# A change to a kernel

A Trainium2 kernel in raw Bass. Each change is traced through the code before it is run; then its result is given, and at the end why.

## The inputs

From the reference program:

~~~python
kernel_name = 'mk_vit_tower_d1_tok_img1024_r4_7b8331'
~~~

The reference program's inputs, by name, type and shape:

~~~text
x: float32 [8, 512, 256, 4]
L0_tok_weight: float32 [256, 4]
L0_tok_weighted_sum: float32 [256, 256]
L0_attn_qkv_w: float32 [768, 256]
L0_attn_qkv_b: float32 [768]
L0_attn_out_w: float32 [256, 256]
L0_attn_out_b: float32 [256]
L0_ffn_Wg: float32 [256, 8]
L0_ffn_bg: float32 [8]
L0_ffn_W1: float32 [8, 256, 1024]
L0_ffn_b1: float32 [8, 1024]
L0_ffn_W2: float32 [8, 1024, 256]
L0_ffn_b2: float32 [8, 256]
~~~

## The kernel

This version passes the check below. Parts that the changes do not touch are left out, as marked.

~~~python
from contextlib import ExitStack
import concourse.bass as bass
from concourse import mybir
F32 = mybir.dt.float32
F32R = mybir.dt.float32r
F16 = mybir.dt.float16
I32 = mybir.dt.int32
ALU = mybir.AluOpType
ACT = mybir.ActivationFunctionType
AX = mybir.AxisListType
P = 128
BATCHES = 8
TOKENS = 512
TT = TOKENS // P
D = 256
DK = D // P
TAPS = 4
XK = D * TAPS // P
HEADS = 16
HD = D // HEADS
GROUPS = HEADS // 4
QKV = 3 * D
EXPERTS = 8
HIDDEN = 1024
# ... lines 25 to 31 stand in the diff
SCORE_SCALE = HD ** -0.5
ONE_BITS = 127 << 23
EXPONENT = 0x7F800000
RSQRT_GUESS = 0x5F3759DF
TOP = 2.0 ** 14
FLOOR = 2.0 ** -40
def attention_order():
# ... lines 39 to 48 stand in the diff
        steps.append((first + PACE * (2 * u + 3) + 0.1, "weigh", u))
    for g in range(GROUPS):
        steps += [(first + PACE * (8 * (g + 1) + 1) + 0.15, "out_copy", g),
                  (first + PACE * (8 * (g + 1) + 3) + 0.2, "out_turn", g)]
# ... lines 53 to 59 stand in the diff
    return steps
PACE = 0.67
MIX = [1.2, 2.7, 4.2, 5.7]
PIECES = 4
def bodies():
    attention = attention_order()
# ... lines 66 to 78 stand in the diff
                while waiting:
                    order.append(waiting.pop(0)[1:])
                if hand and c == CHUNKS:
                    order.append(("hand_x", 0))
            if c >= LAG:
                order.append(("f2", c - LAG))
                if (c - LAG) % HM == HM - 1:
# ... lines 86 to 101 stand in the diff
        self.sem, self.per_batch = sem, per_batch
    def at(self, batch, count):
        return batch * self.per_batch + count
def wait(eng, signal, batch, count):
    value = signal.at(batch, count)
    if not (isinstance(value, int) and value <= 0):
        eng.wait_ge(signal.sem, value)
class Chain:
    def __init__(self, sem):
        self.sem, self.per_batch, self.count = sem, None, 0
# ... lines 112 to 115 left out
    def link(self, eng, ins):
        ins.then_inc(self.sem, 1)
        self.count += 1
        base = 0 if self.per_batch is None else self.batch * self.per_batch
        eng.wait_ge(self.sem, base + self.count)
def build(nc, x_t, mix_w, mix_sum_t, qkv_w_t, qkv_b, out_w_t, out_b, gate_w, gate_b, w1, b1_t, w2, b2,
# ... lines 122 to 125 left out
    with ExitStack() as ctx:
        def sb(name, shape, dt=F32):
            return ctx.enter_context(nc.sbuf_tensor(name, shape, dt))
        def bank(name):
            return ctx.enter_context(nc.psum_tensor(name, [P, 512], F32))
        def sem(name):
            return ctx.enter_context(nc.semaphore(name))
        def signal(name, per_batch):
            return Signal(sem(name), per_batch)
        ident = sb("ident", [P, P])
# ... lines 136 to 138 left out
        outw = sb("outw", [P, 2, DK, D], F32R)
        qkvb = sb("qkvb", [P, QKV])
        outb = sb("outb", [P, D])
        gatew = sb("gatew", [P, DK, EXPERTS])
        gateb = sb("gateb", [P, EXPERTS])
        b2sb = sb("b2sb", [EXPERTS, D])
        b1raw = sb("b1raw", [P, EXPERTS, HM])
# ... lines 146 to 148 left out
        unscale = sb("unscale", [P, EXPERTS])
        raw = sb("raw", [P, 4096])
        w1s = [sb(f"w1s{i}", [P, 2, DK, HIDDEN], F16) for i in range(2)]
        w2s = [sb(f"w2s{i}", [P, 2, HM, D], F16) for i in range(2)]
# ... lines 153 to 160 stand in the diff
        stack = sb("stack", [P, 2, HEADS, 4, HD], F16)
        qt = sb("qt", [P, HEADS // 2, TOKENS], F16)
        kt = sb("kt", [P, HEADS // 2, TOKENS], F16)
        v1 = sb("v1", [P, TT, HEADS, 2, HD])
# ... lines 165 to 170 stand in the diff
        mean = sb("mean", [P, TT])
        var = sb("var", [P, TT])
        gap = sb("gap", [P, TT])
        ss = sb("ss", [P, TT, 2 * HEADS])
        y1 = sb("y1", [P, TT * 2 * HEADS])
# ... lines 176 to 187 stand in the diff
        gw = sb("gw", [P, TT, EXPERTS])
        gs = sb("gs", [P, TT])
        accn = sb("accn", [P, TT, D])
# ... lines 191 to 194 left out
        mx = sb("mx", [P, 3])
# ... lines 196 to 200 left out
        bank_s = [bank(f"bank_s{i}") for i in range(2)]
        bank_m = bank("bank_m")
        bank_o = bank("bank_o")
# ... lines 204 to 209 stand in the diff
        proj_in = sem("proj_in")
# ... lines 211 to 217 stand in the diff
        scale_v = Chain(sem("scale_v"))
        parts_hi = sem("parts_hi")
        parts_lo = sem("parts_lo")
# ... lines 221 to 229 left out
        ln1_turned = signal("ln1_turned", TT)
        ln1_hi = signal("ln1_hi", TT)
        ln1_lo = signal("ln1_lo", TT)
# ... lines 233 to 242 stand in the diff
        exped = signal("exped", 4 * UNITS)
        weighed = signal("weighed", UNITS)
        o_out = signal("o_out", GROUPS)
        o_turned = signal("o_turned", GROUPS)
        att_out = signal("att_out", GROUPS)
        att_turned = signal("att_turned", TT)
        att_hi = signal("att_hi", TT)
        att_lo = signal("att_lo", TT)
        projected = signal("projected", TT)
        h2_out = signal("h2_out", TT)
        ln2_out = signal("ln2_out", TT)
        ln2_turned = signal("ln2_turned", TT)
        ln2_wide = signal("ln2_wide", 2 * TT)
        ln2_lo = signal("ln2_lo", TT)
        gated = signal("gated", TT)
        logit = signal("logit", 1)
# ... lines 259 to 261 left out
        gt_out = signal("gt_out", 1)
        b2_done = signal("b2_done", 2)
        att_v = Chain(sem("att_v"))
        accn_ready = signal("accn_ready", 2)
# ... lines 266 to 271 left out
        gate_unscaled = signal("gate_unscaled", EXPERTS)
        acc_done = signal("acc_done", EXPERTS * TT)
        stored = signal("stored", 16)
# ... lines 275 to 280 stand in the diff
            cut = slice(1024 * quarter, 1024 * (quarter + 1))
            return (w[:, part].rearrange("p k n -> p (k n)")[:, cut],
                    raw[:, 2048 * half:2048 * (half + 1)][:, cut], scl[:, half:half + 1])
# ... lines 284 to 302 left out
        def _(sp):
            def load_x(b, tiles):
                for t in tiles:
                    wait(sp, x_lo, b, 2 * (t - 1))
                    wait(sp, x_hi, b, 2 * (t - 1))
                    sp.dma_start(xraw[t % 2][:], x_t[b * TT + t]).then_inc(x_in[t % 2].sem, 16)
            sp.dma_start(sums, mix_sum_t.rearrange("(k p) o -> p k o", p=P)).then_inc(mix_in, 16)
            sp.dma_start(taps, mix_w.partition_broadcast(P)).then_inc(mix_in, 16)
# ... lines 311 to 316 left out
            for dst, src in ((ident, unit), (qkvb, qkv_b.partition_broadcast(P)), (cos, rope_cos), (sin, rope_sin),
                             (outb, out_b.partition_broadcast(P)), (gatew, gate_w.rearrange("(k p) e -> p k e", p=P)),
                             (gateb, gate_b.partition_broadcast(P)), (b1raw, b1_t), (b2sb, b2)):
                sp.dma_start(dst[:], src).then_inc(consts_in, 16)
# ... lines 321 to 333 stand in the diff
                sp.dma_start(w1_parts[e], w1s[e % 2][:]).then_inc(parts_out[e % 2], 16)
                sp.dma_start(w2_parts[e], w2s[e % 2][:]).then_inc(parts_out[e % 2], 16)
            def load_expert(b, e):
                s = e % 2
                wait(sp, z_ready, b, HM * (e - 1))
                sp.dma_start(w1s[s][:], w1_parts[e]).then_inc(w1_in[s].sem, 16)
                wait(sp, f2_done, b, HM * (e - 1))
                sp.dma_start(w2s[s][:], w2_parts[e]).then_inc(w2_in[s].sem, 16)
            def store(b):
                wait(sp, acc_done, b, EXPERTS * TT)
                sp.dma_start(out[b].rearrange("(t p) d -> p t d", p=P), acc[:]).then_inc(stored.sem, 16)
# ... lines 345 to 376 left out
            sp.wait_ge(stored.sem, 16 * BATCHES)
        @block.gpsimd
        def _(pool):
            def steps(stage, n, fb, ab):
                if stage == "f1":
                    wait(pool, h_hi, fb, 2 * (n + 1))
# ... lines 383 to 392 stand in the diff
                    pool.tensor_tensor(resid[:], resid[:], outb[:].unsqueeze(1).broadcast_to([P, TT, D]),
                                       ALU.add).then_inc(resid_biased.sem, 1)
            pool.memset(v1[:, :, :, 1, :], 1.0).then_inc(pool_consts, 1)
            pool.wait_ge(consts_in, 16 * 9)
            pool.tensor_copy(ident16[:], ident[:]).then_inc(pool_consts, 1)
            run(pool, steps)
        @block.scalar
        def _(act):
            def copy(out_ap, in_ap):
                return act.activation(out_ap, in_ap, ACT.Copy)
            for i in range(2):
                act.wait_ge(mix_made, i + 1)
                copy(flat_mix[0][:, half_mix[i]], made[:, half_mix[i]]).then_inc(set_hi, 1)
            def split_x(b, t):
                wait(act, x_in[t % 2], b, 16 * (t // 2 + 1))
                for half in range(2):
                    wait(act, x_used, b, 2 * (t - 1) + half + 1)
                    copy(xh[:, half_x[half]], xraw[t % 2][:, half_x[half]]).then_inc(x_hi.sem, 1)
            def steps(stage, n, fb, ab):
                if stage == "split":
                    split_x(ab, n)
                elif stage == "projections":
                    act.wait_ge(proj_in, 32)
                    copy(qkvw[:, 0].rearrange("p k n -> p (k n)"), raw_qkv).then_inc(set_hi, 1)
# ... lines 417 to 435 stand in the diff
                        wait(act, weighed, ab, u - 1)
                    for j in range(2):
                        wait(act, scored, ab, 2 * n + j + 1)
                        act.activation(probs[u % 2][:, 2 * half + j, :], score_bank(2 * n + j, fb is None)[:, :], ACT.Exp,
                                       scale=SCORE_SCALE).then_inc(exped.sem, 1)
                elif stage == "out_copy":
                    wait(act, weighed, ab, 4 * (n + 1))
                    wait(act, o_turned, ab, n)
# ... lines 444 to 465 stand in the diff
                    wait(act, h_lo, fb, n - 1)
                    act.activation(h32[n % 2][:], bank_h[n % 2][:, :], ACT.Relu,
                                   bias=b1s[:, e, m:m + 1]).then_inc(h_hi.sem, 1)
                    wait(act, f2_done, fb, n - HBUFS + 1)
                    act.activation(hh[n % HBUFS][:], bank_h[n % 2][:, :], ACT.Relu,
                                   bias=b1s[:, e, m:m + 1]).then_inc(h_hi.sem, 1)
                elif stage == "parts":
                    e, p = divmod(n, PIECES)
                    act.wait_ge(scales, e + 1)
                    if e >= 2 and p == 0:
                        act.wait_ge(parts_out[e % 2], 32 * (e // 2))
                        wait(act, z_ready, 0, HM * (e - 1))
                    if e >= 2 and p == PIECES // 2:
                        wait(act, f2_done, 0, HM * (e - 1))
                    high, cut, scale = piece(n, 0)
                    act.activation(high, cut, ACT.Copy, scale=scale).then_inc(parts_hi, 1)
            run(act, steps)
        @block.tensor
        def _(pe):
            def parts(out_ap, high, low, w, lo_w, start=True, stop=True):
                n = len(high)
                for k in range(n):
                    pe.matmul(out_ap, high[k], w[k], start=start and k == 0, stop=False, skip_group_check=True)
                    pe.matmul(out_ap, high[k], lo_w[k], start=False, stop=False, skip_group_check=True)
# ... lines 490 to 498 stand in the diff
                    wait(pe, mixed_out, ab, 2 * (n - 1))
                    if n == 0 and fb is None:
                        pe.wait_ge(set_lo, 2)
                    if n < 2:
                        wait(pe, accn_ready, ab, 0)
                    for half in range(2):
# ... lines 505 to 507 left out
                        last = parts(bank_s[n % 2][:, 0:D], [xh[:, k, :] for k in ks], [xl[:, k, :] for k in ks],
                                     [mix[:, 0, k, :] for k in ks], [mix[:, 1, k, :] for k in ks],
                                     start=half == 0, stop=half == 1)
# ... lines 511 to 522 stand in the diff
                    wait(pe, mixed_out, ab, 2 * TT)
# ... lines 524 to 550 stand in the diff
                        wait(pe, qt_out, ab, TT)
                        wait(pe, kt_out, ab, TT)
                    for j in range(2):
                        h = 4 * g + 2 * half + j
                        lo = 64 * j
                        wait(pe, exped, ab, 2 * n + j - (3 if fb is None else 1))
                        pe.matmul(score_bank(2 * n + j, fb is None)[:, :], kt[lo:lo + 64, h // 2, tile * P:(tile + 1) * P],
                                  qt[lo:lo + 64, h // 2, :], start=True, stop=True).then_inc(scored.sem, 1)
                elif stage == "weigh":
                    g, tile = divmod(n, TT)
                    wait(pe, exped, ab, 4 * (n + 1))
                    if n == 0:
                        wait(pe, qkv_out, ab, 2 * TT)
                        wait(pe, logit, ab, 0)
                    if tile == 0:
                        wait(pe, o_out, ab, g)
                    for j in range(4):
                        h = 4 * g + j
                        last = pe.matmul(bank_o[32 * j:32 * j + 32, :],
                                         v1[:, tile, h, :, :].rearrange("p s d -> p (s d)"),
                                         probs[n % 2][:, j, :], start=(tile == 0), stop=(tile == TT - 1),
                                         skip_group_check=True)
                    last.then_inc(weighed.sem, 1)
                elif stage == "out_turn":
                    wait(pe, o_out, ab, n + 1)
                    wait(pe, att_out, ab, n)
                    wait(pe, ln1_lo, ab, TT)
                    for t in range(TT):
                        last = pe.transpose(turn_ps[:, t, :], osb[:, t * P:(t + 1) * P], ident[:])
# ... lines 580 to 607 stand in the diff
                    wait(pe, gweight, ab, 1)
                    wait(pe, ln2_wide, ab, 2 * TT)
                    for t in range(TT):
                        last = pe.transpose(bank_m[0:EXPERTS, t * P:(t + 1) * P], wg[:, t, :], ident[:])
                    last.then_inc(gturned.sem, 1)
                elif stage == "bias2":
                    wait(pe, gt_out, ab, 1)
                    wait(pe, h2_out, ab, TT)
                    for t in range(TT):
                        last = pe.matmul(bank_s[t // 2][:, t % 2 * D:(t % 2 + 1) * D], wt[:, t * P:(t + 1) * P],
# ... lines 618 to 620 left out
                elif stage == "f1":
# ... lines 622 to 630 left out
                    for k in range(DK):
                        for wp, xp in ((0, 0), (0, 1), (1, 0)):
                            last = pe.matmul(bank_h[n % 2][:, :], w[:, wp, k, m * P:(m + 1) * P], x16[:, xp, k, :],
# ... lines 634 to 636 left out
                elif stage == "f2":
# ... lines 638 to 644 left out
                    for t in range(TT):
# ... lines 646 to 648 left out
                        high, low = hh[n % HBUFS][:, t * P:(t + 1) * P], hl[n % HBUFS][:, t * P:(t + 1) * P]
# ... lines 650 to 652 left out
                        last = pe.matmul(o, low, w[:, 0, m, :], start=False, stop=(m == HM - 1),
# ... lines 654 to 657 left out
        def _(dve):
            dve.wait_ge(mix_in, 32)
            rows = made.rearrange("p (k o) -> p k o", o=D)
            for i in range(2):
                for k in range(XK // 2 * i, XK // 2 * (i + 1)):
                    ins = dve.tensor_tensor(rows[:, k, :], sums[:, k % DK, :], taps[:, k // DK, :], ALU.mult)
                ins.then_inc(mix_made, 1)
            for i in range(2):
                dve.wait_ge(set_hi, i + 1)
                dve.tensor_tensor(flat_mix[1][:, half_mix[i]], made[:, half_mix[i]],
                                  flat_mix[0][:, half_mix[i]].bitcast(F32), ALU.subtract).then_inc(set_lo, 1)
            def rsqrt(v, n):
                a, b, c = y1[:, 0:n], y2[:, 0:n], y3[:, 0:n]
                att_v.link(dve, dve.tensor_scalar(b.bitcast(I32), v.bitcast(I32), 1, None,
# ... lines 672 to 678 stand in the diff
            def norm_scale(b):
                dve.tensor_tensor(gap[:], stats[:, :, 0, 1], stats[:, :, 1, 1], ALU.subtract)
                dve.tensor_tensor(mean[:], stats[:, :, 0, 1], stats[:, :, 1, 1], ALU.add)
                att_v.link(dve, dve.tensor_tensor(var[:], stats[:, :, 0, 2], stats[:, :, 1, 2], ALU.add))
# ... lines 683 to 687 left out
            def steps(stage, n, fb, ab):
# ... lines 689 to 697 left out
                elif stage == "projections":
                    for w, cut in ((qkvw, raw_qkv), (outw, raw_out)):
                        high, low = (w[:, part].rearrange("p k n -> p (k n)") for part in range(2))
                        dve.wait_ge(set_hi, 3 if w is qkvw else 4)
                        dve.tensor_tensor(low, cut, high.bitcast(F32), ALU.subtract).then_inc(set_lo, 1)
                elif stage == "mix":
                    wait(dve, x_used, ab, 2 * (n + 1))
                    dve.tensor_copy(resid[:, n, :], bank_s[n % 2][:, 0:D]).then_inc(mixed_out.sem, 1)
                    dve.bn_stats(stats[:, n].rearrange("p h s -> p (h s)"), bank_s[n % 2][:, 0:D])\
                       .then_inc(mixed_out.sem, 1)
                elif stage == "ln1":
# ... lines 709 to 712 left out
                    wait(dve, ln2_turned, ab, 0)
                    for t in range(TT):
                        dve.tensor_scalar(normed[:, t, :], resid[:, t, :], mean[:, t:t + 1], y1[:, t:t + 1],
# ... lines 716 to 723 stand in the diff
                    if n == 0:
                        wait(dve, weighed, ab, 0)
                    att_v.link(dve, dve.tensor_tensor(qk[:, n, :], bank_s[0][:, :], qkvb[:, 0:2 * D], ALU.add))
                    dve.tensor_tensor(v1[:, n, :, 0, :], bank_s[1][:, 0:D].rearrange("p (h d) -> p h d", d=HD),
                                      qkvb[:, 2 * D:QKV].rearrange("p (h d) -> p h d", d=HD), ALU.add)\
# ... lines 729 to 739 stand in the diff
                    sines = sin[:, n, :].rearrange("p (f two) -> p f two", two=2)
                    for side in range(2):
# ... lines 742 to 776 stand in the diff
                    att_v.link(dve, dve.reciprocal(rc[:], rows[:, :, :, HD]))
                    if n == 0:
                        wait(dve, att_turned, ab, 0)
                    dve.tensor_tensor(att[:, :, n * 4 * HD:(n + 1) * 4 * HD].rearrange("p t (j d) -> p t j d", d=HD),
                                      rows[:, :, :, 0:HD], rc[:].unsqueeze(3).broadcast_to([P, TT, 4, HD]),
# ... lines 782 to 789 stand in the diff
                    wait(dve, resid_biased, ab, 1)
                    wait(dve, handed_acc, ab, 0)
                    ins = dve.tensor_tensor(accn[:, n, :], bank_s[n % 2][:, 0:D], resid[:, n, :], ALU.add)
                    ins.then_inc(h2_out.sem, 1)
                    wait(dve, h2_out, ab, n + 1)
                    att_v.link(dve, dve.bn_stats(stats[:, n].rearrange("p h s -> p (h s)"), accn[:, n, :]))
                elif stage == "ln2":
                    norm_scale(ab)
                    wait(dve, ln1_turned, ab, TT)
                    for t in range(TT):
                        dve.tensor_scalar(normed[:, t, :], accn[:, t, :], mean[:, t:t + 1], y1[:, t:t + 1],
                                          ALU.subtract, ALU.mult).then_inc(ln2_out.sem, 1)
# ... lines 802 to 808 stand in the diff
                    dve.tensor_tensor(lg[:], bank_o[:, 0:TT * EXPERTS].rearrange("p (t e) -> p t e", t=TT),
                                      gateb[:].unsqueeze(1).broadcast_to([P, TT, EXPERTS]), ALU.add)\
                       .then_inc(logit.sem, 1)
                    wait(dve, gexp, ab, 1)
                    att_v.link(dve, dve.tensor_scalar(pg[:], eg[:], 1.0, None, ALU.add))
                    att_v.link(dve, dve.reciprocal(pg[:], pg[:]))
                    wait(dve, gturned, ab, 0)
                    flat = [z[:].rearrange("p t e -> p (t e)") for z in (wg, lg, pg)]
# ... lines 817 to 819 left out
                    dve.tensor_copy(gwn[:], wg[:]).then_inc(accn_ready.sem, 1)
                elif stage == "bias2":
                    wait(dve, b2_done, ab, 2)
                    for s in range(2):
                        cut = accn[:, 2 * s:2 * s + 2, :].rearrange("p t d -> p (t d)")
                        ins = dve.tensor_tensor(cut, bank_s[s][:, :], cut, ALU.add)
                    ins.then_inc(accn_ready.sem, 1)
                elif stage == "hand_x":
                    if fb is not None:
                        wait(dve, z_ready, fb, CHUNKS)
# ... lines 830 to 839 stand in the diff
                    wait(dve, f2_done, fb, HM * (n + 1))
                    wait(dve, handed_acc, fb, 2)
                    wait(dve, acc_done, fb, TT * n)
                    dve.tensor_scalar(gs[:], gw[:, :, n], unscale[:, n:n + 1], None, ALU.mult)\
                       .then_inc(gate_unscaled.sem, 1)
                    wait(dve, gate_unscaled, fb, n + 1)
                    for t in range(TT):
                        dve.scalar_tensor_tensor(acc[:, t, :], bank_f[t // 2][:, t % 2 * D:(t % 2 + 1) * D],
# ... lines 848 to 859 stand in the diff
                    dve.wait_ge(parts_hi, n + 1)
                    high, _, _ = piece(n, 0)
                    low, cut, scale = piece(n, 1)
                    dve.scalar_tensor_tensor(low, cut, scale, high, ALU.mult, ALU.subtract).then_inc(parts_lo, 1)
            def make_scales(e):
                link = scale_v.link
                dve.wait_ge(maxima_all, e + 1)
# ... lines 867 to 890 left out
def kernel(**inputs):
# ... lines 892 to 918 left out
    for name, a in laid.items():
        a = _np.ascontiguousarray(a)
        arrays[f"in_{name}_dram"] = a
        args.append(nc.dram_tensor(f"in_{name}_dram", a.shape, _mybir.dt.from_np(a.dtype), kind="ExternalInput").ap())
    for n, (shape, dtype) in enumerate(_OUTS):
        dt = _mybir.dt.from_np(_np.dtype(dtype))
        args.append(nc.dram_tensor(f"out_{n}_dram", shape, dt, kind="ExternalOutput").ap())
# ... lines 926 to 929 left out
~~~

## The check

Each version is built for the chip and then run in the instruction-level simulator with its race detector on. The run must end, and the outputs must be finite and agree with the reference within bounds. A version can fail by a data race, a semaphore race, a deadlock, NaN or inf, wrong values, a read of memory that it has not written, or a refusal by the build. The simulator fills memory that was never written with NaN and refuses most reads of bytes that still belong to an earlier tile.

## Change 1, to the kernel above

~~~diff
--- before.py
+++ after.py
@@ -25,7 +25,7 @@
 HM = HIDDEN // P
 CHUNKS = EXPERTS * HM
 LAG = 2
-HBUFS = 4
+HBUFS = 3
 UNITS = GROUPS * TT
 LN_EPS = 1e-5
 NORM_EPS = 1e-12
@@ -39,10 +39,10 @@
     steps = []
     for t in range(TT):
         steps += [(MIX[max(t - 2, 0)] + 0.4 if t > 1 else 0.3 * (t + 1), "split", t), (MIX[t], "mix", t),
-                  (8 + 1.5 * t, "ln1_turn", t), (9 + 1.5 * t, "qkv", t), (9.6 + 1.5 * t, "rotate", t),
-                  (17 + 1.5 * t, "stack", t), (18.5 + 1.5 * t, "qk_turn", t)]
+                  (8 + 1.5 * t, "ln1_turn", t), (9.55 + 1.5 * t, "qkv", t), (9.6 + 1.5 * t, "rotate", t),
+                  (16.2 + 1.5 * t, "unit", t), (17.6 + 1.5 * t, "stack", t), (19 + 1.5 * t, "qk_turn", t)]
     steps += [(6.2, "ln1", 0), (15, "qk_norm", 0)]
-    first = 24.2
+    first = 24.6
     for n in range(2 * UNITS):
         steps.append((first + PACE * n, "scores", n))
     for u in range(UNITS):
@@ -53,7 +53,7 @@
     tail = first + PACE * (2 * UNITS + 4) + 1
     for t in range(TT):
         steps += [(tail + t, "att_turn", t), (tail + t + 1.1, "project", t), (tail + 7.6 + 0.8 * t, "ln2_turn", t),
-                  (tail + 8.3 + 0.8 * t, "logits", t)]
+                  (tail + 8.5 + 0.8 * t, "logits", t)]
     steps += [(tail + 5.2, "ln2", 0), (tail + 11.2, "gates", 0), (tail + 12.7, "gates_turn", 0),
               (tail + 13.7, "bias2", 0)]
     steps.sort(key=lambda s: s[0])
@@ -66,13 +66,15 @@
     prep = [(0.4 + 0.9 * p, "parts", PIECES + p) for p in range(PIECES)]
     for e in range(2, EXPERTS):
         start = HM * (e - 1)
-        prep += [(start + 0.3, "maxima", e), (start + 1.4, "scales", e)]
+        prep += [(start - 1.3, "maxima", 2 * e), (start + 0.3, "maxima", 2 * e + 1), (start + 0.9, "scales", e)]
         prep += [(start + at, "parts", PIECES * e + p) for p, at in enumerate((2.3, 3.1, 3.9, 4.7))]
     def merge(waiting, hand):
         waiting, order = sorted(waiting, key=lambda s: s[0]), []
         for c in range(CHUNKS + LAG):
             if c < CHUNKS:
                 order.append(("f1", c))
+                if c == HM // 2:
+                    order.append(("hand_acc", 0))
                 while waiting and waiting[0][0] < c + 0.5:
                     order.append(waiting.pop(0)[1:])
             else:
@@ -86,16 +88,16 @@
                     order.append(("acc", (c - LAG) // HM))
             while waiting and waiting[0][0] < c + 1:
                 order.append(waiting.pop(0)[1:])
-        return order + [("hand_acc", 0)] * hand
+        return order
     between = {("split", 2): [("projections", 0)],
-               ("scores", 3): [("maxima", 0), ("scales", 0)],
+               ("scores", 3): [("maxima", 0), ("maxima", 1), ("scales", 0)],
                ("scores", 7): [("parts", 0)], ("scores", 11): [("parts", 1)],
                ("scores", 15): [("parts", 2)], ("scores", 19): [("parts", 3)],
-               ("scores", 31): [("maxima", 1), ("scales", 1)]}
+               ("scores", 31): [("maxima", 2), ("maxima", 3), ("scales", 1)]}
     first = []
     for step in attention:
         first += [step[1:]] + between.get(step[1:], [])
-    first += [("hand_x", 0), ("hand_acc", 0)]
+    first.append(("hand_x", 0))
     return first, merge(attention + prep, True), merge(attention, True), merge([], False)
 class Signal:
     def __init__(self, sem, per_batch):
@@ -153,8 +155,8 @@
         xraw = [sb(f"xraw{i}", [P, XK, P]) for i in range(2)]
         resid = sb("resid", [P, TT, D])
         normed = sb("normed", [P, TT, D])
-        turned_h = sb("turned_h", [P, DK, P], F32R)
-        turned_l = sb("turned_l", [P, DK, P], F32R)
+        turned_h = sb("turned_h", [P, 2, DK, P], F32R)
+        turned_l = sb("turned_l", [P, 2, DK, P], F32R)
         qk = sb("qk", [P, TT, 2 * D])
         tmp_a = sb("tmp_a", [P, 2 * D])
         tmp_b = sb("tmp_b", [P, 2 * D])
@@ -165,6 +167,7 @@
         probs = [sb(f"probs{i}", [P, 4, TOKENS]) for i in range(2)]
         xh = sb("xh", [P, XK, P], F32R)
         xl = sb("xl", [P, XK, P], F32R)
+        squares = probs[0][:, 0, :]
         osb = tmp_b
         att = normed
         stats = sb("stats", [P, TT, 2, 3])
@@ -176,12 +179,12 @@
         y2 = sb("y2", [P, TT * 2 * HEADS])
         y3 = sb("y3", [P, TT * 2 * HEADS])
         rc = sb("rc", [P, TT, 4])
-        wide = sb("wide", [P, DK, P])
+        wide = sb("wide", [P, 2, DK, P])
         lg = sb("lg", [P, TT, EXPERTS])
         eg = sb("eg", [P, TT, EXPERTS])
         pg = sb("pg", [P, TT, EXPERTS])
         wg = sb("wg", [P, TT, EXPERTS])
-        wt = sb("wt", [EXPERTS, TOKENS])
+        wt = tmp_a[0:EXPERTS, :]
         x16n = sb("x16n", [P, 2, DK, TOKENS], F16)
         x16 = sb("x16", [P, 2, DK, TOKENS], F16)
         gwn = sb("gwn", [P, TT, EXPERTS])
@@ -204,6 +207,7 @@
         bank_h = [bank(f"bank_h{i}") for i in range(2)]
         bank_f = [bank(f"bank_f{i}") for i in range(2)]
         turn_ps = bank_m[:, :].rearrange("p (k t) -> p k t", t=P)
+        tile_ps = bank_m[:, :].rearrange("p (i k t) -> p i k t", i=2, t=P)
         consts_in = sem("consts_in")
         pool_consts = sem("pool_consts")
         mix_in = sem("mix_in")
@@ -211,7 +215,7 @@
         mix_made = sem("mix_made")
         set_hi = sem("set_hi")
         set_lo = sem("set_lo")
-        raw_in = sem("raw_in")
+        raw_in = [sem(f"raw_in{i}") for i in range(2)]
         maxima = sem("maxima")
         maxima_all = sem("maxima_all")
         scales = sem("scales")
@@ -233,10 +237,12 @@
         resid_biased = signal("resid_biased", 1)
         qkv_done = signal("qkv_done", TT)
         qkv_out = signal("qkv_out", 2 * TT)
+        squared = signal("squared", TT)
+        summed = signal("summed", TT)
         qk_unit = signal("qk_unit", TT)
-        stack_hi = signal("stack_hi", TT)
+        stack_hi = signal("stack_hi", 2 * TT)
         stack_ready = signal("stack_ready", 2 * TT)
-        stack_turned = signal("stack_turned", TT)
+        stack_turned = signal("stack_turned", 2 * TT)
         qt_out = signal("qt_out", TT)
         kt_out = signal("kt_out", TT)
         scored = signal("scored", 4 * UNITS)
@@ -275,6 +281,11 @@
         block = ctx.enter_context(nc.Block())
         def score_bank(n, alone):
             return ([bank_s[0], bank_s[1], bank_h[0], bank_h[1]] if alone else bank_s)[n % (4 if alone else 2)]
+        def stack_slots(t, a):
+            high, low = ((stack[:, 0, :, 0:4:2, :], stack[:, 0, :, 1:4:2, :]) if a == 0 else
+                         (stack[:, 1, :, 0:2, :], stack[:, 1, :, 2:4, :]))
+            values = (tmp_a, tmp_b)[t % 2][:, a * D:(a + 1) * D].rearrange("p (h d) -> p h d", d=HD)
+            return high, low, values.unsqueeze(2).broadcast_to([P, HEADS, 2, HD])
         def piece(p, part):
             half, quarter = divmod(p % PIECES, PIECES // 2)
             w = (w2s if half else w1s)[p // PIECES % 2]
@@ -321,13 +332,15 @@
             load_x(0, [2, 3])
             def load_raw(e):
                 if e:
-                    sp.wait_ge(parts_lo, PIECES * e)
+                    sp.wait_ge(parts_lo, PIECES * (e - 1) + PIECES // 2)
                 else:
                     sp.wait_ge(set_lo, 4)
                 sp.dma_start(raw[:, 0:2048].rearrange("p (k n) -> p k n", k=DK),
-                             w1[e].rearrange("(k p) n -> p k n", p=P)).then_inc(raw_in, 16)
+                             w1[e].rearrange("(k p) n -> p k n", p=P)).then_inc(raw_in[0], 16)
+                if e:
+                    sp.wait_ge(parts_lo, PIECES * e)
                 sp.dma_start(raw[:, 2048:4096].rearrange("p (k n) -> p k n", k=HM),
-                             w2[e].rearrange("(k p) n -> p k n", p=P)).then_inc(raw_in, 16)
+                             w2[e].rearrange("(k p) n -> p k n", p=P)).then_inc(raw_in[1], 16)
             def store_parts(e):
                 sp.wait_ge(parts_hi, PIECES * (e + 1))
                 sp.wait_ge(parts_lo, PIECES * (e + 1))
@@ -383,10 +396,11 @@
                     wait(pool, f2_done, fb, n - HBUFS + 1)
                     pool.tensor_tensor(hl[n % HBUFS][:], h32[n % 2][:], hh[n % HBUFS][:], ALU.subtract)\
                         .then_inc(h_lo.sem, 1)
-                elif stage == "maxima":
-                    pool.wait_ge(maxima, 3 * (n + 1))
-                    if n:
-                        pool.wait_ge(scales, n)
+                elif stage == "maxima" and n % 2:
+                    e = n // 2
+                    pool.wait_ge(maxima, 3 * (e + 1))
+                    if e:
+                        pool.wait_ge(scales, e)
                     pool.partition_all_reduce(mxr[:], mx[:], P, bass.bass_isa.ReduceOp.max).then_inc(maxima_all, 1)
                 elif stage == "qkv" and n == TT - 1:
                     wait(pool, ln1_out, ab, TT)
@@ -417,19 +431,28 @@
                     copy(outw[:, 0].rearrange("p k n -> p (k n)"), raw_out).then_inc(set_hi, 1)
                 elif stage == "ln1_turn":
                     wait(act, ln1_turned, ab, n + 1)
-                    wait(act, qkv_done, ab, n)
+                    if n >= 2:
+                        wait(act, qkv_done, ab, n - 1)
                     wait(act, projected, ab, 0)
-                    copy(turned_h[:], turn_ps[:, 0:DK, :]).then_inc(ln1_hi.sem, 1)
+                    copy(turned_h[:, n % 2], tile_ps[:, n % 2]).then_inc(ln1_hi.sem, 1)
+                elif stage == "rotate":
+                    wait(act, qkv_out, ab, 2 * (n + 1))
+                    wait(act, summed, ab, n)
+                    wait(act, weighed, ab, 0)
+                    act.activation(squares, qk[:, n, :], ACT.Square).then_inc(squared.sem, 1)
                 elif stage == "stack":
                     wait(act, qk_unit, ab, n + 1)
-                    wait(act, stack_turned, ab, n)
-                    copy(stack[:, :, :, 0, :], tmp_a[:].rearrange("p (a h d) -> p a h d", a=2, d=HD))\
-                        .then_inc(stack_hi.sem, 1)
+                    for a in range(2):
+                        wait(act, stack_turned, ab, 2 * (n - 1) + a + 1)
+                        high, _, unit_qk = stack_slots(n, a)
+                        copy(high, unit_qk).then_inc(stack_hi.sem, 1)
                 elif stage == "qk_turn":
-                    wait(act, stack_turned, ab, n + 1)
-                    wait(act, scored, ab, 0)
-                    copy(qt[:, :, n * P:(n + 1) * P],
-                         bank_s[0][:, :].bitcast(F16).rearrange("p (h t) -> p h t", t=P)).then_inc(qt_out.sem, 1)
+                    for a, (dst, done) in enumerate(((qt, qt_out), (kt, kt_out))):
+                        wait(act, stack_turned, ab, 2 * n + a + 1)
+                        if a == 0:
+                            wait(act, scored, ab, 0)
+                        copy(dst[:, :, n * P:(n + 1) * P],
+                             bank_s[a][:, :].bitcast(F16).rearrange("p (h t) -> p h t", t=P)).then_inc(done.sem, 1)
                 elif stage == "scores":
                     u, half = divmod(n, 2)
                     if half == 0:
@@ -444,22 +467,24 @@
                     copy(osb[:], bank_o[:, :]).then_inc(o_out.sem, 1)
                 elif stage == "att_turn":
                     wait(act, att_turned, ab, n + 1)
-                    wait(act, projected, ab, n)
+                    if n >= 2:
+                        wait(act, projected, ab, n - 1)
                     wait(act, qkv_done, ab, TT)
-                    copy(turned_h[:], turn_ps[:, 0:DK, :]).then_inc(att_hi.sem, 1)
+                    copy(turned_h[:, n % 2], tile_ps[:, n % 2]).then_inc(att_hi.sem, 1)
                 elif stage == "ln2_turn":
                     wait(act, ln2_turned, ab, n + 1)
-                    wait(act, gated, ab, n)
-                    wait(act, ln2_lo, ab, n)
-                    copy(wide[:], turn_ps[:, 0:DK, :]).then_inc(ln2_wide.sem, 1)
+                    if n >= 2:
+                        wait(act, gated, ab, n - 1)
+                        wait(act, ln2_lo, ab, n - 1)
+                    copy(wide[:, n % 2], tile_ps[:, n % 2]).then_inc(ln2_wide.sem, 1)
                     wait(act, handed_x, ab, 0)
-                    copy(x16n[:, 0, :, n * P:(n + 1) * P], turn_ps[:, 0:DK, :]).then_inc(ln2_wide.sem, 1)
+                    copy(x16n[:, 0, :, n * P:(n + 1) * P], tile_ps[:, n % 2]).then_inc(ln2_wide.sem, 1)
                 elif stage == "gates":
                     wait(act, logit, ab, 1)
                     act.activation(eg[:], lg[:], ACT.Exp, scale=-1.0).then_inc(gexp.sem, 1)
                 elif stage == "gates_turn":
                     wait(act, gturned, ab, 1)
-                    copy(wt[:, :], bank_m[0:EXPERTS, :]).then_inc(gt_out.sem, 1)
+                    copy(wt, bank_m[0:EXPERTS, :]).then_inc(gt_out.sem, 1)
                 elif stage == "f1":
                     e, m = divmod(n, HM)
                     wait(act, z_ready, fb, n + 1)
@@ -490,9 +515,9 @@
                     last = pe.matmul(out_ap, low[k], w[k], start=False, stop=stop and k == n - 1,
                                      skip_group_check=True)
                 return last
-            def turn(signal_, source):
+            def turn(signal_, t, source):
                 for k in range(DK):
-                    last = pe.transpose(turn_ps[:, k, :], source(k), ident[:])
+                    last = pe.transpose(tile_ps[:, t % 2, k, :], source(k), ident[:])
                 last.then_inc(signal_.sem, 1)
             def steps(stage, n, fb, ab):
                 if stage == "mix":
@@ -511,12 +536,13 @@
                         last.then_inc(x_used.sem, 1)
                 elif stage == "ln1_turn":
                     wait(pe, ln1_out, ab, n + 1)
-                    wait(pe, ln1_lo, ab, n)
+                    if n >= 2:
+                        wait(pe, ln1_lo, ab, n - 1)
                     if n == 0:
                         wait(pe, gt_out, ab, 0)
                     if n == 0 and fb is None:
                         pe.wait_ge(consts_in, 16 * 9)
-                    turn(ln1_turned, lambda k: normed[:, n, k * P:(k + 1) * P])
+                    turn(ln1_turned, n, lambda k: normed[:, n, k * P:(k + 1) * P])
                 elif stage == "qkv":
                     wait(pe, ln1_hi, ab, n + 1)
                     wait(pe, ln1_lo, ab, n + 1)
@@ -524,27 +550,26 @@
                     wait(pe, qkv_out, ab, 2 * n)
                     if n == 0 and fb is None:
                         pe.wait_ge(set_lo, 4)
-                    high = [turned_h[:, k, :] for k in range(DK)]
-                    low = [turned_l[:, k, :] for k in range(DK)]
+                    high = [turned_h[:, n % 2, k, :] for k in range(DK)]
+                    low = [turned_l[:, n % 2, k, :] for k in range(DK)]
                     parts(bank_s[0][:, :], high, low, [qkvw[:, 0, k, 0:2 * D] for k in range(DK)],
                           [qkvw[:, 1, k, 0:2 * D] for k in range(DK)])
                     last = parts(bank_s[1][:, 0:D], high, low, [qkvw[:, 0, k, 2 * D:QKV] for k in range(DK)],
                                  [qkvw[:, 1, k, 2 * D:QKV] for k in range(DK)])
                     last.then_inc(qkv_done.sem, 1)
                 elif stage == "qk_turn":
-                    wait(pe, stack_ready, ab, 2 * (n + 1))
                     wait(pe, qkv_out, ab, 2 * TT)
-                    wait(pe, qt_out, ab, n)
-                    wait(pe, kt_out, ab, n)
                     if n == 0 and fb is None:
                         pe.wait_ge(pool_consts, 2)
                     for a in range(2):
+                        wait(pe, stack_ready, ab, 2 * n + a + 1)
+                        wait(pe, (qt_out, kt_out)[a], ab, n)
                         turned = bank_s[a][:, :].bitcast(F16).rearrange("p (h t) -> p h t", t=P)
                         for h in range(HEADS // 2):
                             last = pe.transpose(turned[:, h, :],
                                                 stack[:, a, 2 * h:2 * h + 2, :, :].rearrange("p h s d -> p (h s d)"),
                                                 ident16[:])
-                    last.then_inc(stack_turned.sem, 1)
+                        last.then_inc(stack_turned.sem, 1)
                 elif stage == "scores":
                     (g, tile), half = divmod(n // 2, TT), n % 2
                     if n == 0:
@@ -580,28 +605,30 @@
                     last.then_inc(o_turned.sem, 1)
                 elif stage == "att_turn":
                     wait(pe, att_out, ab, GROUPS)
-                    wait(pe, att_lo, ab, n)
-                    turn(att_turned, lambda k: att[:, n, k * P:(k + 1) * P])
+                    if n >= 2:
+                        wait(pe, att_lo, ab, n - 1)
+                    turn(att_turned, n, lambda k: att[:, n, k * P:(k + 1) * P])
                 elif stage == "project":
                     wait(pe, att_hi, ab, n + 1)
                     wait(pe, att_lo, ab, n + 1)
                     wait(pe, exped, ab, 4 * UNITS)
                     wait(pe, h2_out, ab, n - 1)
-                    last = parts(bank_s[n % 2][:, 0:D], [turned_h[:, k, :] for k in range(DK)],
-                                 [turned_l[:, k, :] for k in range(DK)], [outw[:, 0, k, :] for k in range(DK)],
+                    last = parts(bank_s[n % 2][:, 0:D], [turned_h[:, n % 2, k, :] for k in range(DK)],
+                                 [turned_l[:, n % 2, k, :] for k in range(DK)], [outw[:, 0, k, :] for k in range(DK)],
                                  [outw[:, 1, k, :] for k in range(DK)])
                     last.then_inc(projected.sem, 1)
                 elif stage == "ln2_turn":
                     wait(pe, ln2_out, ab, n + 1)
                     wait(pe, att_lo, ab, TT)
-                    wait(pe, ln2_wide, ab, 2 * n)
-                    turn(ln2_turned, lambda k: normed[:, n, k * P:(k + 1) * P])
+                    if n >= 2:
+                        wait(pe, ln2_wide, ab, 2 * (n - 1))
+                    turn(ln2_turned, n, lambda k: normed[:, n, k * P:(k + 1) * P])
                 elif stage == "logits":
                     wait(pe, ln2_wide, ab, 2 * n + 1)
                     if n == 0:
                         wait(pe, o_out, ab, GROUPS)
                     for k in range(DK):
-                        last = pe.matmul(bank_o[:, n * EXPERTS:(n + 1) * EXPERTS], wide[:, k, :], gatew[:, k, :],
+                        last = pe.matmul(bank_o[:, n * EXPERTS:(n + 1) * EXPERTS], wide[:, n % 2, k, :], gatew[:, k, :],
                                          start=(k == 0), stop=(k == DK - 1), skip_group_check=True)
                     last.then_inc(gated.sem, 1)
                 elif stage == "gates_turn":
@@ -672,7 +699,7 @@
                                                   ALU.logical_shift_right))
                 att_v.link(dve, dve.tensor_scalar(a.bitcast(I32), b.bitcast(I32), -1.0, float(RSQRT_GUESS),
                                                   ALU.mult, ALU.add))
-                for _ in range(4):
+                for _ in range(3):
                     att_v.link(dve, dve.scalar_tensor_tensor(b, a, -0.5, a, ALU.mult, ALU.mult))
                     att_v.link(dve, dve.tensor_tensor(c, b, v, ALU.mult))
                     att_v.link(dve, dve.scalar_tensor_tensor(a, c, 1.5, a, ALU.add, ALU.mult))
@@ -716,8 +743,10 @@
                                           ALU.subtract, ALU.mult).then_inc(ln1_out.sem, 1)
                 elif stage == "ln1_turn":
                     wait(dve, ln1_hi, ab, n + 1)
-                    wait(dve, qkv_done, ab, n)
-                    dve.tensor_tensor(turned_l[:], turn_ps[:, 0:DK, :], turned_h[:].bitcast(F32), ALU.subtract)\
+                    if n >= 2:
+                        wait(dve, qkv_done, ab, n - 1)
+                    dve.tensor_tensor(turned_l[:, n % 2], tile_ps[:, n % 2], turned_h[:, n % 2].bitcast(F32),
+                                      ALU.subtract)\
                        .then_inc(ln1_lo.sem, 1)
                 elif stage == "qkv":
                     wait(dve, qkv_done, ab, n + 1)
@@ -729,11 +758,10 @@
                        .then_inc(qkv_out.sem, 2)
                 elif stage == "rotate":
                     row = qk[:, n, :]
-                    att_v.link(dve, dve.tensor_tensor(tmp_a[:], row, row, ALU.mult))
-                    att_v.link(dve, dve.tensor_reduce(ss[:, n, :], tmp_a[:].rearrange("p (h d) -> p h d", d=HD),
-                                                      AX.X, ALU.add))
                     heads = row.rearrange("p (h d) -> p h d", d=HD)
                     c = cos[:, n, :].unsqueeze(1).broadcast_to([P, 2 * HEADS, HD])
+                    if n == 0:
+                        wait(dve, b2_done, ab, 0)
                     dve.tensor_tensor(tmp_a[:].rearrange("p (h d) -> p h d", d=HD), heads, c, ALU.mult)
                     pairs = row.rearrange("p (h f two) -> p h f two", f=HD // 2, two=2)
                     swapped = tmp_b[:].rearrange("p (h f two) -> p h f two", f=HD // 2, two=2)
@@ -742,35 +770,28 @@
                         s = sines[:, :, side].unsqueeze(1).broadcast_to([P, 2 * HEADS, HD // 2])
                         ins = dve.tensor_tensor(swapped[:, :, :, side], pairs[:, :, :, 1 - side], s, ALU.mult)
                     att_v.link(dve, ins)
-                    att_v.link(dve, dve.tensor_tensor(row, tmp_a[:], tmp_b[:], ALU.add))
+                    wait(dve, squared, ab, n + 1)
+                    dve.tensor_tensor(row, tmp_a[:], tmp_b[:], ALU.add)
+                    dve.tensor_reduce(ss[:, n, :], squares.rearrange("p (h d) -> p h d", d=HD), AX.X, ALU.add)\
+                       .then_inc(summed.sem, 1)
                 elif stage == "qk_norm":
+                    wait(dve, summed, ab, TT)
                     flat = ss[:].rearrange("p t h -> p (t h)")
                     att_v.link(dve, dve.tensor_scalar(flat, flat, NORM_EPS * NORM_EPS, None, ALU.max))
                     rsqrt(flat, TT * 2 * HEADS)
-                elif stage == "stack":
-                    wait(dve, stack_hi, ab, n)
+                elif stage == "unit":
                     scale = y1[:, n * 2 * HEADS:(n + 1) * 2 * HEADS].unsqueeze(2)\
                         .broadcast_to([P, 2 * HEADS, HD])
-                    dve.tensor_tensor(tmp_a[:].rearrange("p (h d) -> p h d", d=HD),
+                    dve.tensor_tensor((tmp_a, tmp_b)[n % 2][:].rearrange("p (h d) -> p h d", d=HD),
                                       qk[:, n, :].rearrange("p (h d) -> p h d", d=HD), scale, ALU.mult)\
                        .then_inc(qk_unit.sem, 1)
-                    wait(dve, stack_hi, ab, n + 1)
-                    wait(dve, stack_turned, ab, n)
-                    both = tmp_a[:].rearrange("p (a h d) -> p a h d", a=2, d=HD)
+                elif stage == "stack":
                     wait(dve, qk_unit, ab, n + 1)
-                    dve.tensor_tensor(stack[:, 0, :, 1, :], both[:, 0], stack[:, 0, :, 0, :], ALU.subtract)
-                    att_v.link(dve, dve.tensor_tensor(stack[:, 1, :, 2, :], both[:, 1], stack[:, 1, :, 0, :],
-                                                      ALU.subtract))
-                    dve.tensor_copy(stack[:, 0, :, 2:4, :], stack[:, 0, :, 0:2, :]).then_inc(stack_ready.sem, 1)
-                    for s in (0, 2):
-                        ins = dve.tensor_copy(stack[:, 1, :, s + 1, :], stack[:, 1, :, s, :])
-                    ins.then_inc(stack_ready.sem, 1)
-                elif stage == "qk_turn":
-                    wait(dve, stack_turned, ab, n + 1)
-                    wait(dve, scored, ab, 0)
-                    dve.tensor_copy(kt[:, :, n * P:(n + 1) * P],
-                                    bank_s[1][:, :].bitcast(F16).rearrange("p (h t) -> p h t", t=P))\
-                       .then_inc(kt_out.sem, 1)
+                    for a in range(2):
+                        high, low, unit_qk = stack_slots(n, a)
+                        wait(dve, stack_hi, ab, 2 * n + a + 1)
+                        wait(dve, stack_turned, ab, 2 * (n - 1) + a + 1)
+                        dve.tensor_tensor(low, unit_qk, high, ALU.subtract).then_inc(stack_ready.sem, 1)
                 elif stage == "out_turn":
                     wait(dve, o_turned, ab, n + 1)
                     rows = bank_m[:, :].rearrange("p (t j d) -> p t j d", t=TT, j=4)
@@ -782,8 +803,10 @@
                                       ALU.mult).then_inc(att_out.sem, 1)
                 elif stage == "att_turn":
                     wait(dve, att_hi, ab, n + 1)
-                    wait(dve, projected, ab, n)
-                    dve.tensor_tensor(turned_l[:], turn_ps[:, 0:DK, :], turned_h[:].bitcast(F32), ALU.subtract)\
+                    if n >= 2:
+                        wait(dve, projected, ab, n - 1)
+                    dve.tensor_tensor(turned_l[:, n % 2], tile_ps[:, n % 2], turned_h[:, n % 2].bitcast(F32),
+                                      ALU.subtract)\
                        .then_inc(att_lo.sem, 1)
                 elif stage == "project":
                     wait(dve, projected, ab, n + 1)
@@ -802,7 +825,7 @@
                 elif stage == "ln2_turn":
                     wait(dve, ln2_wide, ab, 2 * (n + 1))
                     cut = slice(n * P, (n + 1) * P)
-                    dve.tensor_tensor(x16n[:, 1, :, cut], wide[:], x16n[:, 0, :, cut], ALU.subtract)\
+                    dve.tensor_tensor(x16n[:, 1, :, cut], wide[:, n % 2], x16n[:, 0, :, cut], ALU.subtract)\
                        .then_inc(ln2_lo.sem, 1)
                 elif stage == "gates":
                     wait(dve, gated, ab, TT)
@@ -830,10 +853,9 @@
                     wait(dve, ln2_lo, ab, TT)
                     dve.tensor_copy(x16[:], x16n[:]).then_inc(handed_x.sem, 1)
                 elif stage == "hand_acc":
-                    if fb is not None:
-                        wait(dve, stored, fb, 16)
-                        wait(dve, acc_done, fb, EXPERTS * TT)
-                    wait(dve, accn_ready, ab, 2)
+                    wait(dve, stored, fb, 0)
+                    wait(dve, acc_done, fb, 0)
+                    wait(dve, accn_ready, fb, 2)
                     dve.tensor_copy(gw[:], gwn[:]).then_inc(handed_acc.sem, 1)
                     dve.tensor_copy(acc[:], accn[:]).then_inc(handed_acc.sem, 1)
                 elif stage == "acc":
@@ -848,12 +870,15 @@
                                                  gs[:, t:t + 1], acc[:, t, :], ALU.mult, ALU.add)\
                            .then_inc(acc_done.sem, 1)
                 elif stage == "maxima":
-                    dve.wait_ge(raw_in, 32 * (n + 1))
-                    if n:
-                        dve.wait_ge(maxima_all, n)
-                    for k, values in enumerate((raw[:, 0:2048], raw[:, 2048:4096], b1raw[:, n, :])):
-                        dve.tensor_reduce(mx[:, k:k + 1], values, AX.X, ALU.max, apply_absolute_value=True)\
+                    e, second = divmod(n, 2)
+                    dve.wait_ge(raw_in[second], 16 * (e + 1))
+                    if e:
+                        dve.wait_ge(maxima_all, e)
+                    if not second:
+                        dve.tensor_reduce(mx[:, 2:3], b1raw[:, e, :], AX.X, ALU.max, apply_absolute_value=True)\
                            .then_inc(maxima, 1)
+                    dve.tensor_reduce(mx[:, second:second + 1], raw[:, 2048 * second:2048 * (second + 1)], AX.X,
+                                      ALU.max, apply_absolute_value=True).then_inc(maxima, 1)
                 elif stage == "scales":
                     make_scales(n)
                 elif stage == "parts":
~~~

### Trace

1. Hunks in order.
- Constants: `HBUFS` 4 to 3 (the `hh`/`hl` slots).
- Schedule: `qkv` moves to 9.55 + 1.5t, a `unit` stage is added, `stack`, `qk_turn`, `first` and `logits` shift, `maxima` splits in two, and `hand_acc` moves to c == 4 of the merged body.
- Buffers: `turned_h`, `turned_l` and `wide` gain a two-slot axis, `squares` aliases `probs[0][:, 0, :]`, `wt` aliases `tmp_a`, and `tile_ps` views `bank_m` as two halves.
- Semaphores: `raw_in` becomes two; `squared` and `summed` are new; `stack_hi` and `stack_turned` count 2 per tile. `stack_slots` is new.
- SP: `load_raw` waits per half. Pool: all-reduce on odd `maxima`.
- ACT: two-slot copies, `Square`, two-part `stack`, and both `qt` and `kt` copies.
- PE: two-slot turns; `qk_turn` signals per a.
- DVE: three Newton trips, two-slot lows, new `rotate`, `unit`, `stack`, `hand_acc` and `maxima`.

2. `HBUFS = 3`: does the wait `f2_done, fb, n - HBUFS + 1` still protect `hh[n % 3]`? For n = 3 it asks for count 1, so f2(0), the reader of slot 0, is done. For n = 40 it asks for 38, so f2(37) is done, and 37 % 3 = 40 % 3 = 1. At a batch boundary 64 % 3 = 1, so chunk 63 sits in slot 0 and the next chunk 0 also takes slot 0, while the wait asks only for 64b - 2, which covers chunk 61. The gap is covered elsewhere: ACT first runs `wait(act, z_ready, fb, n + 1)`, and PE issues the new f1(0) after f2(63). The Trainium skill's TensorE page states that matmuls complete in program order. Pool's `hl` write follows `h_hi`. Slots hold.

3. `hand_acc` after f1(4). DVE waits `stored, fb, 0`, `acc_done, fb, 0` and `accn_ready, fb, 2`. For fb = 0 these are 0, 0 and 2. The first `acc` comes at c = 9, after it, and waits `handed_acc` 2. The next batch's `accn` write in `project` waits `handed_acc, ab, 0`, that is 2·ab, and comes late in the same body. Each body with an fb, the last included, runs it once. The SP order of `store` is in left-out lines; nothing printed makes a cycle.

4. `maxima` halves. Stage 2e increments `maxima` twice (b1 and the first half) and stage 2e + 1 once, so `3 * (e + 1)` on Pool is met. `mx` is rewritten only after `maxima_all` e. The first-half load of e waits `parts_lo` 4(e-1) + 2; `piece` puts p = 0, 1 in half 0, and each DVE low waits for ACT's high, so both readers are done. The second half waits 4e. For e = 1 these are 2 and 4, met at scores 11 and 19, before `maxima` 2 at scores 31. For e = 2, `maxima` 4 falls at 6.7, after parts 4 to 7. No count is short.

5. `squares`. ACT waits `qkv_out` 2(n+1), `summed` n and `weighed` of earlier batches, so PE has finished reading `probs[0]`. DVE overwrites `row` only after `squared` n + 1, and the reduce reads `squares` after the same wait. `qk_norm` waits `summed` 4, and the later exp write to `probs[0]` depends on `qk_norm` through `unit`, `stack` and `scored`. `row` precedes the reduce on DVE, whose queue is strict FIFO, and is read by `unit` after the `summed` wait. All ordered.

6. `unit` and `stack`. Times: unit 0 16.2, stack 0 17.6, unit 1 17.7, stack 1 19.1, unit 2 19.2. Could unit 2 overwrite `tmp_a` under ACT's copy for tile 0? stack 0 on DVE waited `stack_hi` 1 and 2, so no. Slot contents: a = 0 gives high in 0, 2 and low in 1, 3; a = 1 gives high in 0, 1 and low in 2, 3, the old layout. Operands have three free dimensions, like the `att` multiply. The `stack_turned` wait 2(n-1) + a + 1 is the previous use of that a: for n = 0, a = 0 of batch 1 it is 8 - 1 = 7, tile 3's a = 0.

7. `qk_turn`. PE fills `bank_s[a]` after `stack_ready` 2n + a + 1 and `qt_out` or `kt_out` n; ACT reads bank a after 2n + a + 1. While ACT reads `bank_s[0]`, PE writes `bank_s[1]`, a different bank. This is sound.

8. `wt = tmp_a[0:EXPERTS, :]`. ACT writes it after `gturned`, late in the batch; PE reads it in `bias2`; the next `rotate` 0 on DVE waits `b2_done, ab, 0`. Three Newton trips from a guess within a few percent reach about 1e-10 in exact arithmetic, below fp32 rounding.

9. `tile_ps` is `bank_m[:, :]` split as i = 2, k = 2, t = 128. Both halves are columns 0–255 and 256–511 of one [P, 512] F32 tensor: 2 KiB, one bank. Are accesses to the two halves ordered? PE order in `ln1_turn`: turn 0 at 8, turn 1 at 9.5, qkv 0 at 9.55. Turn 1 waits `ln1_out` 2, and the line `if n >= 2: wait(pe, ln1_lo, ab, n - 1)` does not apply. DVE's `ln1` issues all four `normed` tiles with no dependence on the turns. After `ln1_turned` 1, ACT runs `copy(turned_h[:, 0], tile_ps[:, 0])`, reading all 128 partitions of `bank_m`, while PE transposes tile 1 into the same bank. The old `wait(pe, ln1_lo, ab, n)` held turn 1 until both reads of tile 0 ended; it is gone.

10. Does any other line order that pair? ACT's copy waits `ln1_turned` 1, `projected` of earlier batches, and nothing about turn 1. PE's turn 1 waits nothing that ACT's copy raises. Turn 2 waits `ln1_lo` 1, so it may run beside ACT's copy of tile 1. DVE's `turned_l` read of tile 0 can likewise meet ACT's copy of tile 1, which waits only `ln1_turned` 2. The same holds in `att_turn` (PE waits `att_lo` n - 1 from n = 2) and `ln2_turn` (`ln2_wide` 2(n - 1)).

11. The Trainium skill's PSUM page says that two engines on one bank and quadrant at once raise a collision even at disjoint columns, read against read included, and tells the author to guard by bank and quadrant rather than by address. Bytes are disjoint here, and slot reuse by address is right: turn 2 into half 0 waits for tile 0's low. So the fault is purely a bank conflict.

12. Remaining two-slot buffers: `turned_h` slot n % 2 waits `qkv_done` n - 1 or `projected` n - 1 from n = 2, so use n - 2 is finished. `wide` waits `gated` and `ln2_lo` n - 1. For n < 2, `wide`'s previous batch is closed by ACT's `gates` waiting `logit`, which follows `gated` 4 and the lows on DVE. SBUF change is small.

13. Weighing: byte ordering, counts and queue order close everywhere. The one thing left open is unordered use of the two halves of `bank_m`, PE writing one while ACT or DVE reads the other or DVE reading one while ACT reads the other, met first in `ln1_turn` 1 of batch 0, with nothing to order it. The expected result is a bank conflict report; the remaining doubt is whether the detector judges by bank or only by bytes.

Verdict before the run: it fails with a data race (chance of passing: 42 in 100).

### Result

The version failed with a data race.

~~~text
PsumBankConflict: PSUM bank conflict (core 0): Activation READ(bank_m) and the earlier PE WRITE(bank_m) both use PSUM bank 2, partitions 0-31, and nothing orders them: the earlier instruction is PE instruction #100 and engine Activation is only synchronized with PE instructions through #98.
Prior Instruction I-3572 :  PE Matmult out=[dt.float32@bank_m_set+384:[[512, 128], [1, 128]]] in=[dt.float32@ident_set:[[128, 128], [1, 128]], dt.float32@normed_set+384:[[1024, 128], [1, 128]]] start_tensor_calc=True stop_tensor_calc=True is_transpose=True tile_size=(128, 128) tile_position=(0, 0)  update:S[ln1_turned]++1
Current Instruction I-1258 : ACT Activation wait:S[ln1_turned]>=1 out=[dt.float32r@turned_h_set:[[512, 128], [1, 256]]] in=[dt.float32@bank_m_set:[[512, 128], [1, 256]], 0, 1, 0] func=ActivationFunctionType.Copy  update:S[ln1_hi]++1
~~~

## Trying a fix

Step 9 found this: PE #100 writes `bank_m_set+384`, turn 1's last transpose, while the `turned_h` copy waiting `ln1_turned` 1 knows PE only through #98. Each turn must wait for every read of the preceding tile, in `ln1_turn`, `att_turn` and `ln2_turn` alike; no bank is spare.

~~~diff
--- before.py
+++ after.py
@@ -537,6 +537,5 @@
                 elif stage == "ln1_turn":
                     wait(pe, ln1_out, ab, n + 1)
-                    if n >= 2:
-                        wait(pe, ln1_lo, ab, n - 1)
+                    wait(pe, ln1_lo, ab, n)
                     if n == 0:
                         wait(pe, gt_out, ab, 0)
@@ -606,6 +605,5 @@
                 elif stage == "att_turn":
                     wait(pe, att_out, ab, GROUPS)
-                    if n >= 2:
-                        wait(pe, att_lo, ab, n - 1)
+                    wait(pe, att_lo, ab, n)
                     turn(att_turned, n, lambda k: att[:, n, k * P:(k + 1) * P])
                 elif stage == "project":
@@ -621,6 +619,5 @@
                     wait(pe, ln2_out, ab, n + 1)
                     wait(pe, att_lo, ab, TT)
-                    if n >= 2:
-                        wait(pe, ln2_wide, ab, 2 * (n - 1))
+                    wait(pe, ln2_wide, ab, 2 * n)
                     turn(ln2_turned, n, lambda k: normed[:, n, k * P:(k + 1) * P])
                 elif stage == "logits":
~~~

Turn n now follows both reads of tile n - 1, so PE meets no reader, and DVE's low of one tile precedes ACT's copy of the next. The `ln2_turn` count 2n covers both ACT copies. No cycle appears: those reads need `qkv_done`, `projected` or `gated` counts issued earlier on PE. A hidden fault in the new `hand_acc`, `squares` or `stack` ordering remains possible, but their printed counts close. Chance of passing: 83 in 100.

The patched version passed the check.

The pass confirms that ordering each turn after the preceding tile's reads removes the conflict; the patched version was not run on a chip. The patch cures the fault. It gives up overlap between a turn and those reads, but keeps the two-slot `turned_h`, `turned_l` and `wide`. The `att_turn` and `ln2_turn` hunks were not tested alone. "no bank is spare" is false as a limit: all eight are allocated, but `bank_o` is idle during `ln1_turn` and `att_turn`. The list of what the reads need is incomplete: the ACT copies in `ln2_turn` also wait `ln2_lo` of tiles before theirs and `handed_x` of earlier steps, both raised by DVE from work that needs no later turn, so no printed wait closes a cycle.

## Why change 1 failed

Two engines may not use one PSUM bank and partition quadrant unordered, even at disjoint columns; the Trainium skill's PSUM page says so, and the message judges alike. Before the change, `wait(pe, ln1_lo, ab, n)` protected this pair. By that page hardware does not arbitrate, so overlapping accesses would raise `PSUM_COLLISION` and can corrupt reads on a chip (not run).

The trace in hindsight. Steps 9 and 10 hold and decided the case. The result settles step 13's doubt: the checker judges by bank and partitions, not by bytes. The related conflicts of step 10 (turn 2 beside ACT's copy of tile 1, DVE's read beside ACT's, `att_turn`, `ln2_turn`) were not reported separately; the patched version orders all of them through PE's waits. Step 10's "The same holds" is too wide for `ln2_turn` in one part: DVE's low reads `wide` there and not `bank_m`, so only PE and ACT can conflict. Step 3 left the SP order of `store` to unprinted lines, and step 2 takes the stage order from `merge` while `run` is unprinted; neither bears on the fault.

To carry over. When a PSUM buffer is split into two slots and the waits are relaxed by one trip, check that the slots lie in different banks or different partition quadrants, or that other waits still order the engines: unordered accesses by two engines to disjoint columns of one bank still conflict on the same partition quadrant.
